# A change to a kernel

A Trainium2 kernel in raw Bass. Each change is traced through the code before it is run; then its result is given, and at the end why.

## The inputs

From the reference program:

~~~python
kernel_name = 'mk_flamingo_gated_d4_seqx_r8_a27d3c'
~~~

The reference program's inputs, by name, type and shape:

~~~text
x: float32 [32, 128, 128]
ctx_1024: float32 [32, 128, 128]
mask_BxSxS2_ff0: float32 [32, 128, 128]
mask_BxS2_ik0: int32 [32, 128]
g_xattn: float32 [4]
g_ffn: float32 [4]
L0_xattn_wq: float32 [128, 128]
L0_xattn_bq: float32 [128]
L0_xattn_wk: float32 [128, 128]
L0_xattn_bk: float32 [128]
L0_xattn_wv: float32 [128, 128]
L0_xattn_bv: float32 [128]
L0_xattn_wo: float32 [128, 128]
L0_xattn_bo: float32 [128]
L0_ffn_w1: float32 [512, 128]
L0_ffn_w2: float32 [128, 512]
L1_ffn_w_gate: float32 [512, 128]
L1_ffn_w_up: float32 [512, 128]
L1_ffn_w_down: float32 [128, 512]
L2_xattn_w_q: float32 [128, 128]
L2_xattn_w_kv: float32 [128, 16]
L2_xattn_w_concat: float32 [128, 128]
L2_ffn_switch_w: float32 [128, 8]
L2_ffn_switch_b: float32 [8]
L2_ffn_w1: float32 [8, 128, 512]
L2_ffn_b1: float32 [8, 512]
L2_ffn_w2: float32 [8, 512, 128]
L2_ffn_b2: float32 [8, 128]
L3_xattn_WQ: float32 [128, 128]
L3_xattn_WK: float32 [128, 128]
L3_xattn_WV: float32 [128, 128]
L3_xattn_WO: float32 [128, 128]
L3_ffn_W_exp: float32 [128, 512]
L3_ffn_b_exp: float32 [512]
L3_ffn_up_weights: float32 [9, 256, 2, 2]
L3_ffn_up_bias: float32 [512]
L3_ffn_down_weights: float32 [9, 256, 2, 2]
L3_ffn_W_con: float32 [512, 128]
L3_ffn_b_con: float32 [128]
L3_ffn_down_bias: float32 [128]
~~~

## The kernel

This version passes the check below. Parts that the changes do not touch are left out, as marked.

~~~python
from contextlib import ExitStack
import concourse.bass as bass
from concourse import mybir
ALU = mybir.AluOpType
ACT = mybir.ActivationFunctionType
AX = mybir.AxisListType
F32 = mybir.dt.float32
BF16 = mybir.dt.bfloat16
F16 = mybir.dt.float16
I32 = mybir.dt.int32
P = 128
NT = 32
NH, DH = 16, 8
NG, HG = 4, 4
NPART = 3
HR = 32
QT = 4
NQ = NT // QT
NP = NT // 2
HID = 512
NC = HID // P
NE = 8
NS = NT + NE
GC = 8
STAGES = 9
EPS = 1e-5
MAGIC = 1.5 * 2.0 ** 23
HALF_ZERO = 1536.0
TO_HALF = MAGIC + 0x6600
QMAX = 127.0
NEG = -1e9
SCORE_SCALE = DH ** -0.5
L1_SCALE = P ** -0.5
LOOP_FROM = 4
LAST_PHASE = "F3"
ORDER = ["L0", "F0", "L1", "F1", "L2", "F2", "L3", "F3"]
def gated_layers(nc, A, out, q_scratch, v_scratch, o_scratch, slot_in, slot_out):
    phases = ORDER[:ORDER.index(LAST_PHASE) + 1]
    ctx = ExitStack()
    with ctx:
        def sb(name, shape, dt=F32):
            return ctx.enter_context(nc.sbuf_tensor(name, shape, dt))
        def sem(name):
            return ctx.enter_context(nc.semaphore(name))
        bank_pair = [ctx.enter_context(nc.psum_tensor(f"bank{2 * i}{2 * i + 1}", [P, 2, 512], F32)) for i in range(4)]
# ... lines 46 to 121 left out
        ctx_one = sb("ctx_one", [P, 2, P])
        xn_quad = sb("xn_quad", [P, QT, P])
        xnT_quad = sb("xnT_quad", [P, QT * P])
        head_of = sb("head_of", [P, NH])
        one_head = sb("one_head", [P, HG])
        max_row = sb("max_row", [P, HG])
        VALS = 2 * QT
        VW = 32
# ... lines 130 to 143 left out
        hidT_bf = hid_bf_space[:, 2 * HID:4 * HID].rearrange("p (b f) -> p b f", b=2)
        xq = o_heads_space[:, :].rearrange("p (n d) -> p n d", d=P)
        xqT_bf = sb("xqT_bf", [P, 2, 2 * P], BF16)
        bit_hid = hid_space.rearrange("p (n f) -> p n f", f=HID)
        bit_gate = q_one[:, 1, 0:2, :].rearrange("p n f -> p (n f)").rearrange("p (n f) -> p n f", f=HID)
        bit_hidT = hid_bf_space[:, 4 * HID:8 * HID].rearrange("p (b f) -> p b f", b=2)
        small = sb("small", [P, 2, 20])
        route_m = sb("route_m", [P, 3, NT])
        expert_no = sb("expert_no", [P, NE])
# ... lines 153 to 163 left out
        def shared_name(name):
            phase, _, signal = name.partition("_")
            if phase in ("F0", "F1"):
                return "bit_" + signal, (phase == "F1" and signal != "hm") * NT
            return name, 0
        def S(name):
            name = shared_name(name)[0]
            if name not in s:
                s[name] = sem(name)
            return s[name]
        def wait(eng, name, value):
            if not isinstance(value, int) or value > 0:
                eng.wait_ge(S(name), value + shared_name(name)[1])
                if not isinstance(value, int) and eng.engine in (nc.sync.engine, nc.gpsimd.engine):
                    eng.sem_inc(S("sp_passed" if eng.engine == nc.sync.engine else "pool_passed"), 1)
        def up_to(value, most):
            return min(value, most) if isinstance(value, int) else value
        def live(u, n=NT):
            return not isinstance(u, int) or 0 <= u < n
        def each_tile(eng, body, lead=1, tail=1, n=NT, loop_from=LOOP_FROM):
            for t in range(-lead, loop_from):
                body(t, t % 2)
            loop_to = n - max(2, 2 * ((lead + 1) // 2))
            with eng.Fori(loop_from, loop_to - 1, 2) as i:
                body(i, 0)
                body(i + 1, 1)
            for t in range(loop_to, n + tail):
                body(t, t % 2)
        def tile_of(buf, t):
            return buf[:, bass.ds(t * P, P)]
        def column(buf, t):
            return buf[:, bass.ds(t, 1)]
        def over_blocks(ap, n):
            return ap.unsqueeze(1).broadcast_to([ap.shape[0], n, ap.shape[1]])
        ATT = {"L0": dict(number=0, gate=0, lag=4), "L2": dict(number=1, gate=2, lag=2),
               "L3": dict(number=2, gate=3, lag=2)}
        STATS_BEFORE = {"L0": 1, "L2": 5, "L3": 7}
        X_LEAD = 10
        def iterations(lag):
            return range(-X_LEAD, NT + lag)
        def quad(t, lead):
            return (t + lead) // QT if (t + lead) % QT == 0 and 0 <= t + lead < NT else None
        def past(eng, name, n):
            if n > 0:
                eng.wait_ge(S(name), n)
        def bit_pairs(layer):
            return NP if layer == "F1" else 0
        def low_halves(ap):
            return ap.bitcast(F16).rearrange("p (f two) -> p two f", two=2)[:, 0, :]
        SET_IDENT, SET_VALS = 5, 9
        block = ctx.enter_context(nc.Block())
        @block.sync
        def _(sp):
# ... lines 217 to 230 left out
            def l0_rows():
                for t in iterations(ATT["L0"]["lag"]):
# ... lines 233 to 245 left out
                    if c is not None:
                        past(sp, "t_xt", c)
                        sp.dma_start(xn_quad[:, :, :].rearrange("i j (h d) -> i (j h) d", d=DH),
                                     q_scratch[QT * c:QT * c + QT].rearrange("u h i d -> i (u h) d")
                                     ).then_inc(S(f"L0_q{c % 2}"), 16)
# ... lines 251 to 272 left out
            sp.dma_start(moe_w2[:, :, :, :].rearrange("p e c d -> p (e c) d"),
                         A["L2_ffn_w2"].rearrange("e (c p) d -> p (e c) d", p=P)).then_inc(S("w_exp"), 16)
            if "F1" in phases:
                sp.wait_ge(S("wq_ready"), 2)
                for i, name in enumerate(("L1_ffn_w_gate", "L1_ffn_w_up")):
# ... lines 278 to 284 left out
            if "F2" in phases:
# ... lines 286 to 299 left out
                each_tile(sp, slots, lead=2, n=NS // 2)
            done = {"L0": "L0_res", "F0": "F0_res", "L1": "L1_res", "F1": "F1_res", "L2": "L2_res",
                    "F2": "B_res", "L3": "L3_res", "F3": "F3_res"}[LAST_PHASE]
            before = 0
            if LAST_PHASE in ("L0", "L2", "L3"):
                done, before = "t_res", NT * ATT[LAST_PHASE]["number"]
            def store(t, p):
                u = t - 1
                if live(u):
                    wait(sp, done, u + 1 + before)
                    sp.dma_start(out[bass.ds(u, 1)].rearrange("u s d -> (u s) d"),
                                 tile_of(x, u)).then_inc(S("stored"), 16)
# ... lines 312 to 314 left out
        def _(pool):
            n_set = 0
            def const(ins):
                nonlocal n_set
                n_set += 1
                ins.then_inc(S("pool_set"), 1)
            def settle():
                pool.wait_ge(S("pool_set"), n_set)
# ... lines 323 to 332 left out
            settle()
            const(pool.memset(vals[:, :, :, DH:DH + 1], 1.0))
            const(pool.memset(nmax_parts[:, :, :], 0.0))
            const(pool.memset(ones_bf[:, :], 1.0))
            settle()
            assert n_set == SET_VALS
            pool.memset(future_add, 0.0).then_inc(S("fut"), 1)
            pool.wait_ge(S("fut"), 1)
            pool.affine_select(out=future_add, in_=future_add, compare_op=ALU.is_ge, fill=NEG,
                               base=0, pattern=[[-1, P]], channel_multiplier=1).then_inc(S("fut"), 1)
            pool.wait_ge(S("fut"), 2)
            pool.tensor_copy(future_bf[:, :], future_add).then_inc(S("fut"), 1)
            pool.memset(zeros[:, :], 0.0).then_inc(S("zero_set"), 1)
            pool.iota(slot_no[:, :], [[1, NS]], base=0, channel_multiplier=0,
                      allow_small_or_imprecise_dtypes=True).then_inc(S("fut"), 1)
            pool.affine_select(out=earlier[:, :], in_=ones[:, :], compare_op=ALU.is_gt, fill=0.0,
                               base=0, pattern=[[1, P]], channel_multiplier=-1).then_inc(S("fut"), 1)
            pool.iota(expert_no[:, :], [[1, NE]], base=0, channel_multiplier=0,
                      allow_small_or_imprecise_dtypes=True).then_inc(S("fut"), 1)
            def keep_ctxT(t, p):
                if live(t + 2):
                    wait(pool, "a_cs", t + 3)
                    pool.tensor_copy(tile_of(contextT, t + 2), oT[:, p, :]).then_inc(S("a_ctxT"), 1)
            each_tile(pool, keep_ctxT, lead=2)
            pool.wait_ge(S("bo"), 1)
            pool.wait_ge(S("a_xn"), NT)
            pool.tensor_tensor(x[:, :].rearrange("p (t d) -> p t d", d=P),
                               x[:, :].rearrange("p (t d) -> p t d", d=P), over_blocks(bo_row[:, :], NT),
                               ALU.add).then_inc(S("x_bo"), 1)
            def butterfly_weights(n):
                src = A["L3_ffn_up_weights"][n] if n < STAGES else A["L3_ffn_down_weights"][2 * STAGES - 1 - n]
                pool.dma_start(bf_w[:, n % 2, :],
                               src.rearrange("k i j -> (k i j)").unsqueeze(0).broadcast_to([P, 1024])
                               ).then_inc(S(f"bf_in{n % 2}"), 16)
            def butterfly(n):
                up = n < STAGES
                k = n if up else 2 * STAGES - 1 - n
                w_n = 2 ** k
                src, dst = n % 2, (n + 1) % 2
                pool.wait_ge(S(f"bf_in{n % 2}"), 16 * (n // 2 + 1))
                wv = bf_w[:, n % 2, :].rearrange("p (n s c) -> p c n s", s=w_n, c=4)
                if up:
                    m = 2
                    def half(buf, i):
                        return buf.rearrange("p m (n two s) -> p two m n s", two=2, s=w_n)[:, i]
                    def tmp(i):
                        return bf_t[:, i, :].rearrange("p (m n s) -> p m n s", m=m, s=w_n)
                    def wgt(c):
                        return wv[:, c].unsqueeze(1).broadcast_to([P, m, HID // 2 // w_n, w_n])
                    a_in, b_in = half(bf_up[:, src], 0), half(bf_up[:, src], 1)
                    a_out, b_out = half(bf_up[:, dst], 0), half(bf_up[:, dst], 1)
                    order = (0, 1, 2, 3)
                else:
                    src, dst = (n - STAGES) % 2, (n - STAGES + 1) % 2
                    def half(buf, i):
                        return buf.rearrange("p (n two s) -> p two n s", two=2, s=w_n)[:, i]
                    def tmp(i):
                        return bf_t[:, i, 0:HID // 2].rearrange("p (n s) -> p n s", s=w_n)
                    def wgt(c):
                        return wv[:, c]
                    a_in, b_in = half(bf_dn[:, src], 0), half(bf_dn[:, src], 1)
                    a_out, b_out = half(bf_dn[:, dst], 0), half(bf_dn[:, dst], 1)
                    order = (0, 2, 1, 3)
                for i, (c, d) in enumerate(zip(order, (a_in, b_in, a_in, b_in))):
                    last = pool.tensor_tensor(tmp(i), d, wgt(c), ALU.mult)
                    last.then_inc(S("bf_step"), 1)
                step = 6 * n + 4
                pool.wait_ge(S("bf_step"), step)
                pool.tensor_tensor(a_out, tmp(0), tmp(1), ALU.add).then_inc(S("bf_step"), 1)
                pool.tensor_tensor(b_out, tmp(2), tmp(3), ALU.add).then_inc(S("bf_step"), 1)
                step = 6 * n + 6
                pool.wait_ge(S("bf_step"), step)
                pool.sem_inc(S("bf_used"), 1)
                if n + 2 < 2 * STAGES:
                    butterfly_weights(n + 2)
            if "F3" in phases:
                pool.wait_ge(S("w_f3"), 16 * 2)
                pool.wait_ge(S("con_T"), 1)
                pool.wait_ge(S("wq_ready"), 5)
                butterfly_weights(0)
                butterfly_weights(1)
            if "F2" in phases:
                pool.wait_ge(S("zeroed"), 16)
                pool.wait_ge(S("R_dest"), 1)
                for t in range(NT):
                    pool.indirect_dma_start(
                        out=slot_in, out_offset=bass.IndirectOffsetOnAxis(ap=dest_int[:, t:t + 1], axis=0),
                        in_=shared[:, t * P:(t + 1) * P], in_offset=None).then_inc(S("scattered"), 16)
                if "F3" in phases:
                    for n in range(STAGES):
                        butterfly(n)
                pool.wait_ge(S("scattered"), 16 * NT)
                pool.wait_ge(S("G_out"), 16 * (NS // 2))
                for t in range(NT):
                    pool.indirect_dma_start(
                        out=shared[:, t * P:(t + 1) * P], out_offset=None, in_=slot_out,
                        in_offset=bass.IndirectOffsetOnAxis(ap=dest_int[:, t:t + 1], axis=0)
                    ).then_inc(S(f"gathered_{t // GC}"), 16)
            if "F3" in phases:
                for n in range(STAGES, 2 * STAGES):
                    butterfly(n)
        @block.scalar
        def _(act):
            def row(name):
                return A[name].unsqueeze(0).broadcast_to([P, A[name].shape[0]])
            act.dma_start(gates[:, 0:4], row("g_xattn")).then_inc(S("gates_in"), 16)
            act.dma_start(gates[:, 4:8], row("g_ffn")).then_inc(S("gates_in"), 16)
            act.dma_start(bq_row[:, :], row("L0_xattn_bq")).then_inc(S("bias_in"), 16)
            act.dma_start(bv_row[:, :], row("L0_xattn_bv")).then_inc(S("bias_in"), 16)
            act.dma_start(bo_row[:, :], row("L0_xattn_bo")).then_inc(S("bias_in"), 16)
            act.dma_start(bk_row[:, :], row("L0_xattn_bk")).then_inc(S("bias_in"), 16)
            act.dma_start(quant_src[:, 0, :].rearrange("p (c d) -> p c d", d=P),
                          A["L0_ffn_w1"].rearrange("(c p) d -> p c d", p=P)).then_inc(S("w_f0"), 16)
            act.dma_start(quant_src[:, 2, :], A["L0_ffn_w2"]).then_inc(S("w_f0"), 16)
            act.dma_start(l2_wq[:, :], A["L2_xattn_w_q"]).then_inc(S("w_att"), 16)
            for i in range(2):
                act.dma_start(l2_wkv[:, i, :].rearrange("p (h d) -> p h d", d=DH),
                              A["L2_xattn_w_kv"][:, i * DH:(i + 1) * DH].unsqueeze(1).broadcast_to([P, NH, DH])
                              ).then_inc(S("w_att"), 16)
            act.dma_start(l2_wo[:, :], A["L2_xattn_w_concat"]).then_inc(S("w_att"), 16)
            act.dma_start(l3_wq[:, :], A["L3_xattn_WQ"]).then_inc(S("w_att"), 16)
            act.dma_start(l3_wkv[:, 0, :], A["L3_xattn_WK"]).then_inc(S("w_att"), 16)
            act.dma_start(l3_wkv[:, 1, :], A["L3_xattn_WV"]).then_inc(S("w_att"), 16)
            act.dma_start(l3_wo[:, :], A["L3_xattn_WO"]).then_inc(S("w_att"), 16)
            act.dma_start(switch_w[:, :], A["L2_ffn_switch_w"]).then_inc(S("w_moe"), 16)
            act.dma_start(switch_b[:, :], row("L2_ffn_switch_b")).then_inc(S("w_moe"), 16)
            act.dma_start(moe_b1n[:, :], A["L2_ffn_b1"].rearrange("e (c p) -> (e c) p", p=P)).then_inc(S("w_moe"), 16)
            act.dma_start(moe_b2_rows[:, :], A["L2_ffn_b2"].rearrange("e d -> (e d)").unsqueeze(0).broadcast_to([P, NE * P])
                          ).then_inc(S("w_moe"), 16)
            act.dma_start(con_nat[:, :, :], A["L3_ffn_W_con"].rearrange("(c p) d -> p c d", p=P)).then_inc(S("w_con"), 16)
            act.dma_start(con_bias[:, 0, :], row("L3_ffn_b_con")).then_inc(S("w_con"), 16)
            act.dma_start(con_bias[:, 1, :], row("L3_ffn_down_bias")).then_inc(S("w_con"), 16)
            act.dma_start(up_row[:, :], A["L3_ffn_up_bias"].unsqueeze(0)).then_inc(S("w_con"), 16)
            act.dma_start(bf_up[:, 0, 0, :], A["L3_ffn_W_exp"]).then_inc(S("w_f3"), 16)
            act.dma_start(bf_up[:, 0, 1, :], row("L3_ffn_b_exp")).then_inc(S("w_f3"), 16)
            act.dma_start(mask_nat[:, :], A["mask_BxS2_ik0"]).then_inc(S("keep_in"), 16)
            act.wait_ge(S("gates_in"), 32)
            act.activation(tgate[:, :], gates[:, :], ACT.Tanh).then_inc(S("tgate"), 1)
            def root(n):
                act.wait_ge(S("var"), n)
                act.activation(var_a[:, :], var_b[:, :], ACT.Sqrt).then_inc(S("std"), 1)
            root(1)
            def l0a(t, p):
                if live(t + 2):
                    wait(act, "a_xt", t + 3)
                    wait(act, "a_qp", t + 1)
                    act.activation(xnT[:, p, :], bank[p][:, 0:P], ACT.Copy).then_inc(S("a_xe"), 1)
            each_tile(act, l0a, lead=2)
            def attention(layer):
                number, own, lag = ATT[layer]["number"], layer != "L0", ATT[layer]["lag"]
                tiles, quads = number * NT, number * NQ
                own_quads = quads - NQ
                if own:
                    act.wait_ge(S("norm"), STATS_BEFORE[layer])
                else:
                    act.wait_ge(S("one_head"), 1)
                def exponentials(u, g):
                    act.wait_ge(S("t_s2"), 2 * (tiles + u) + g + 1)
                    past(act, "t_pv", 2 * (tiles + u - 1) + g + 1)
                    act.activation(probs[:, 2 * g:2 * g + 2, :, :].rearrange("k g i q -> k (g i q)"),
                                   bank_pair[1][:, :, :].rearrange("k g f -> k (g f)"),
                                   ACT.Exp).then_inc(S("t_ex"), 1)
                def one_head_keys(c, i):
                    if i == 0:
                        past(act, "t_s1", 2 * (tiles + QT * (c - 1)))
                        act.wait_ge(S("t_kn"), quads + c + 1)
                    act.activation(k_one[:, c % 2, i, :], k_all[:, c % 2, :], ACT.Copy, scale=one_head[:, i:i + 1]
                                   ).then_inc(S("t_k1"), 1)
                def one_head_queries(c, i):
                    if i == 2:
                        past(act, "t_s2", 2 * (tiles + QT * (c - 1)))
                        act.wait_ge(S("t_qa"), quads + c + 1)
                    act.activation(q_one[:, c % 2, i, :], q_all[:, c % 2, :], ACT.Copy, scale=one_head[:, i:i + 1]
                                   ).then_inc(S("t_q1"), 1)
                for t in iterations(lag):
# ... lines 508 to 537 left out
                    if own and live(u):
                        past(act, "t_xt", quads + u // QT)
                        act.activation(xn_quad[:, u % QT, :], x[:, u * P:(u + 1) * P], ACT.Identity,
                                       bias=shift[:, u:u + 1], scale=rstd[:, u:u + 1]).then_inc(S("t_xn"), 1)
                    c = quad(t, 6)
# ... lines 543 to 558 left out
            attention("L0")
            def bit_ffn(layer, gated):
                pairs = bit_pairs(layer)
                act.wait_ge(S("norm"), 4 if gated else 2)
                for j in range(-5, NP):
                    u = j + 3
                    if live(u, NP):
                        for r in range(2):
                            act.wait_ge(S("bit_hp"), 2 * (pairs + u) + r + 1)
                            if gated:
                                past(act, "bit_hm", 2 * (u - 1) + r + 1)
                                g = act.activation(bit_gate[:, r, :], bank[2 * r], ACT.Silu,
                                                   scale=small[:, u % 2, 12 + r:13 + r])
                            else:
                                past(act, "bit_ht", pairs + u - 1)
                                g = act.activation(bit_hid[:, 2 * (u % 2) + r, :], bank[2 * (u % 2) + r], ACT.Gelu,
                                                   scale=small[:, u % 2, 12 + r:13 + r])
                            g.then_inc(S("bit_ge"), 1)
                    u = j + 5
                    if live(u, NP):
                        past(act, "bit_qx", pairs + u - 1)
                        for n in (2 * u, 2 * u + 1):
                            m = act.activation(xn_quad[:, n % 4, :], tile_of(x, n), ACT.Identity,
                                               bias=shift[:, n:n + 1], scale=rstd[:, n:n + 1])
                        m.then_inc(S("bit_xn"), 1)
                    u = j + 4
                    if live(u, NP):
                        act.wait_ge(S("bit_xt"), pairs + u + 1)
                        past(act, "bit_hp", 2 * (pairs + u - 1))
                        act.activation(xqT_bf[:, u % 2, :], bank[6].bitcast(F16)[:, 0:2 * P], ACT.Copy,
                                       bias=-HALF_ZERO).then_inc(S("bit_xe"), 1)
                    v = j + 2
                    if live(v, NP):
                        act.wait_ge(S("bit_ht"), pairs + v + 1)
                        past(act, "bit_yp", pairs + v - 1)
                        act.activation(bit_hidT[:, v % 2, :], bank[4 + v % 2].bitcast(F16)[:, 0:2 * HID], ACT.Copy,
                                       bias=-HALF_ZERO).then_inc(S("bit_he"), 1)
            if "F0" in phases:
                root(2)
                bit_ffn("F0", False)
            if "L1" in phases:
                root(3)
                def l1(t, p):
# ... lines 602 to 605 left out
                    if live(t + 1):
# ... lines 607 to 609 left out
                        act.activation(hid2[:, 1 - p, 0:P], hid[:, 1 - p, 0:P], ACT.Exp,
                                       bias=small[:, 1 - p, 0:1],
                                       accum_out=small[:, 1 - p, 1:2]).then_inc(S("L1_ex"), 1)
                    if live(t):
                        wait(act, "L1_tp", t + 1)
                        wait(act, "L1_pv", t - 1)
                        act.activation(oT[:, p, :], bank[4 + p][:, 0:P], ACT.Copy).then_inc(S("L1_te"), 1)
                each_tile(act, l1, lead=3)
            if "F1" in phases:
                root(4)
                bit_ffn("F1", True)
            if "L2" in phases:
                root(5)
# ... lines 623 to 625 left out
                def route(t, p):
                    if live(t + 1):
                        wait(act, "R_xt", t + 2)
                        wait(act, "R_lp", t)
                        act.activation(xnT[:, 1 - p, :], bank[1 - p][:, 0:P], ACT.Copy).then_inc(S("R_xe"), 1)
# ... lines 631 to 657 left out
                def f3(t, p):
                    if live(t + 2):
                        wait(act, "F3_xt", t + 3)
                        wait(act, "F3_hp", t + 1)
                        act.activation(xnT[:, p, :], bank[4 + p][:, 0:P], ACT.Copy).then_inc(S("F3_xe"), 1)
                    if live(t + 1):
                        wait(act, "F3_hp", t + 2)
                        wait(act, "F3_yp", t)
                        for c in range(NC):
                            g = act.activation(hid[:, 1 - p, c * P:(c + 1) * P], bank[1 - p][:, c * P:(c + 1) * P],
                                               ACT.Gelu, bias=up_bias[:, c:c + 1])
                        g.then_inc(S("F3_ge"), 1)
                each_tile(act, f3, lead=2)
        @block.tensor
        def _(pe):
# ... lines 673 to 701 left out
            each_tile(pe, l0a, lead=2)
            def attention(layer):
                number, own = ATT[layer]["number"], layer != "L0"
                lag, masked = ATT[layer]["lag"], layer == "L3"
                tiles, quads = number * NT, number * NQ
                own_tiles, own_quads = tiles - NT, quads - NQ
                pe.wait_ge(S("pool_set"), SET_VALS)
                pe.wait_ge(S("fut"), 6)
                if own:
                    pe.wait_ge(S("w_att"), 16 * 8)
                    pe.wait_ge(S("stats"), NT * STATS_BEFORE[layer])
                    if masked:
                        pe.wait_ge(S("keep_diag"), 1)
# ... lines 715 to 717 left out
                wq, wk, wv, wo = {
                    "L0": (None, l0_T[:, 1, :], None, l0_T[:, 3, :]),
                    "L2": (l2_wq[:, :], l2_wkv[:, 0, :], l2_wkv[:, 1, :], l2_wo[:, :]),
                    "L3": (l3_wq[:, :], l3_wkv[:, 0, :], l3_wkv[:, 1, :], l3_wo[:, :])}[layer]
                def group(buf, u, g):
                    at = slice(u % QT * P, u % QT * P + P)
                    rows = slice(HR * g, HR * g + HR)
                    return buf[rows, u // QT % 2, at] if len(buf.shape) == 3 else buf[rows, u // QT % 2, :, at]
# ... lines 726 to 773 left out
                for t in iterations(lag):
# ... lines 775 to 801 left out
                    if c is not None:
# ... lines 803 to 808 left out
                        for j in range(QT):
                            m = pe.transpose(bank[5][:, j * P:(j + 1) * P], xn_quad[:, j, :], ident[:, :])
                        m.then_inc(S("t_xt"), 1)
                    c = quad(t, 5)
# ... lines 813 to 845 left out
            attention("L0")
            def bit_ffn(layer, gated):
                for i in (0, 1, 2):
                    if i == 1 and not gated:
                        continue
                    n = {("F0", 0): 1, ("F0", 2): 2, ("F1", 0): 3, ("F1", 1): 4, ("F1", 2): 5}[layer, i]
                    pe.wait_ge(S("wq_ready"), n)
                    for c in range(NC):
# ... lines 854 to 856 left out
                pe.wait_ge(S("wqT_out"), 2 if not gated else 5)
                pairs = bit_pairs(layer)
                for j in range(-4, NP):
                    u = j + 3
                    if live(u, NP):
                        pe.wait_ge(S("bit_xe"), pairs + u + 1)
                        for r in range(2):
                            xT = xqT_bf[:, u % 2, r * P:(r + 1) * P]
# ... lines 865 to 868 left out
                            else:
                                past(pe, "bit_ge", 2 * (pairs + u - 2) + r + 1)
                                m = pe.matmul(bank[2 * (u % 2) + r], xT, ffn_wT[:, 0, :], start=True, stop=True)
                            m.then_inc(S("bit_hp"), 1)
                    v = j + 1
                    if live(v, NP):
                        pe.wait_ge(S("bit_he"), pairs + v + 1)
                        past(pe, "bit_res", 2 * (pairs + v))
                        for r in range(2):
                            for c in range(NC):
# ... lines 879 to 882 left out
                    u = j + 4
                    if live(u, NP):
                        pe.wait_ge(S("bit_qx"), pairs + u + 1)
                        past(pe, "bit_xe", pairs + u)
                        for r in range(2):
                            m = pe.transpose(bank[6].bitcast(F16)[:, r * P:(r + 1) * P],
                                             low_halves(xq[:, 2 * (u % 2) + r, :]), ident_half[:, :])
                        m.then_inc(S("bit_xt"), 1)
                    v = j + 2
                    if live(v, NP):
                        pe.wait_ge(S("bit_hq"), pairs + v + 1)
                        past(pe, "bit_he", pairs + v - 1)
                        for r in range(2):
                            for c in range(NC):
# ... lines 897 to 900 left out
                        m.then_inc(S("bit_ht"), 1)
            if "F0" in phases:
                pe.wait_ge(S("wsum"), 1)
                pe.matmul(bank[7][:, 0:3], mean_mat[:, :], quant_sum[:, 0:3], start=True,
                          stop=True).then_inc(S("wmean"), 1)
                bit_ffn("F0", False)
            if "L1" in phases:
                def l1(t, p):
# ... lines 909 to 926 left out
                each_tile(pe, l1, lead=3)
            if "F1" in phases:
                pe.wait_ge(S("wsum"), 2)
                pe.matmul(bank[7][:, 0:3], mean_mat[:, :], quant_sum[:, 0:3], start=True,
                          stop=True).then_inc(S("wmean"), 1)
                bit_ffn("F1", True)
            if "L2" in phases:
                attention("L2")
            if "F2" in phases:
                def route(t, p):
                    if live(t + 1):
                        wait(pe, "R_xn", t + 2)
                        wait(pe, "R_xe", t)
                        pe.transpose(bank[1 - p][:, 0:P], xn[:, 1 - p, :], ident[:, :]).then_inc(S("R_xt"), 1)
                    if live(t):
                        wait(pe, "R_xe", t + 1)
                        wait(pe, "R_lg", t - 1)
                        pe.matmul(bank[2 + p][:, 0:NE], xnT[:, p, :], switch_w[:, :], start=True,
                                  stop=True).then_inc(S("R_lp"), 1)
# ... lines 946 to 1021 left out
        def _(dve):
            n_link = 0
            def link(ins):
                nonlocal n_link
                n_link += 1
                ins.then_inc(S("dve_link"), 1)
                dve.wait_ge(S("dve_link"), n_link)
            n_step = 0
            def step(ins):
                nonlocal n_step
                n_step += 1
                ins.then_inc(S("bit_step"), 1)
                return n_step
            def tile_stats(u):
                if isinstance(u, int):
                    dve.bn_stats(stats[:, u, :], x[:, u * P:(u + 1) * P]).then_inc(S("stats"), 1)
                    return
                dve.bn_stats(stats[:, bass.ds(u, 1), :].rearrange("p u s -> p (u s)"), tile_of(x, u)
                             ).then_inc(S("stats"), 1)
            def norm_stats(n, scale_by_keep=False):
# ... lines 1042 to 1048 left out
                link(dve.tensor_scalar(var_b[:, :], var_b[:, :], EPS, None, ALU.add))
                dve.sem_inc(S("var"), 1)
                link(dve.tensor_tensor(mean[:, :], stats[:, :, 1], stats[:, :, 4], ALU.add))
                link(dve.tensor_scalar(mean[:, :], mean[:, :], 0.5, None, ALU.mult))
                dve.wait_ge(S("std"), n)
                link(dve.reciprocal(rstd[:, :], var_a[:, :]))
                if scale_by_keep:
                    link(dve.tensor_tensor(rstd[:, :], rstd[:, :], keep[:, :], ALU.mult))
                link(dve.scalar_tensor_tensor(out=shift[:, :], in0=mean[:, :], scalar=-1.0, in1=rstd[:, :],
                                              op0=ALU.mult, op1=ALU.mult))
                dve.sem_inc(S("norm"), 1)
            def normed(dst, u, name):
                dve.tensor_scalar(dst, tile_of(x, u), column(mean, u), column(rstd, u), ALU.subtract,
                                  ALU.mult).then_inc(S(name), 1)
# ... lines 1063 to 1070 left out
            link(dve.tensor_reduce(max_row[:, :], head_of[:, :].rearrange("p (i g) -> p i g", i=HG), AX.X, ALU.add))
            dve.sem_inc(S("one_head"), 1)
            dve.wait_ge(S("wT"), 1)
            link(dve.tensor_copy(l0_T[:, :, :].rearrange("i n o -> i (n o)"), bank[7][:, :]))
# ... lines 1075 to 1084 left out
            link(dve.tensor_scalar(keep[:, :], bank[5][:, P:P + NT], 0.0, None, ALU.is_equal))
            dve.sem_inc(S("wT_out"), 1)
            dve.wait_ge(S("bias_in"), 64)
            dve.wait_ge(S("tgate"), 1)
# ... lines 1089 to 1107 left out
            each_tile(dve, l0a, lead=3)
            def attention(layer):
                number, own = ATT[layer]["number"], layer != "L0"
                lag, gate = ATT[layer]["lag"], ATT[layer]["gate"]
                tiles, quads = number * NT, number * NQ
                def maxima(u, g):
                    order = 1 - g
                    dve.wait_ge(S("t_s1"), 2 * (tiles + u) + order + 1)
                    dve.tensor_reduce(nmax[:, u % 2, 0, :].rearrange("q (g i) -> q g i", i=HG)[:, 2 * g:2 * g + 2, :],
                                      bank_pair[0][:, :, :].rearrange("q g (i k) -> q g i k", i=HG), AX.X, ALU.max,
                                      negate=True).then_inc(S("t_mx"), 1)
                def one_head_queries(c, i):
                    if i == 0:
                        past(dve, "t_s2", 2 * (tiles + QT * (c - 1)))
                        dve.wait_ge(S("t_qa"), quads + c + 1)
                    dve.tensor_scalar(q_one[:, c % 2, i, :], q_all[:, c % 2, :], one_head[:, i:i + 1], None, ALU.mult
                                      ).then_inc(S("t_q1_dve"), 1)
                def maxima_in_parts(u):
                    done = 4 * (tiles + u)
                    whole, left = nmax[:, u % 2, 0, :], nmax[:, u % 2, 1, :]
                    rows = nmax_parts[:, u % 2, :].rearrange("q (g n i) -> q g n i", g=NG, i=HG)
                    part = [rows[:, :, n, :] for n in range(NPART)]
                    def by_group(ap):
                        return ap.rearrange("q (g i) -> q g i", i=HG)
                    dve.wait_ge(S("t_mx"), 2 * (tiles + u + 1))
                    past(dve, "t_mt", tiles + u - 1)
                    dve.tensor_copy(part[0], by_group(whole)).then_inc(S("t_na"), 1)
                    dve.wait_ge(S("t_na"), done + 1)
                    dve.tensor_tensor(by_group(left), by_group(whole), part[0], ALU.subtract).then_inc(S("t_na"), 1)
                    dve.wait_ge(S("t_na"), done + 2)
                    dve.tensor_copy(part[1], by_group(left)).then_inc(S("t_na"), 1)
                    dve.wait_ge(S("t_na"), done + 3)
                    dve.tensor_tensor(part[2], by_group(left), part[1], ALU.subtract).then_inc(S("t_na"), 1)
                for t in iterations(lag):
# ... lines 1142 to 1174 left out
                    if live(u):
                        sums = bank[6][:, 0:2 * P].rearrange("q (h c) -> q h c", h=NH)
                        dve.wait_ge(S("t_ut"), tiles + u + 1)
                        past(dve, "t_on", tiles + u)
                        link(dve.reciprocal(o_inv[:, :], sums[:, :, DH]))
                        if own:
                            past(dve, "t_ot", tiles + u - 1)
                        elif u >= 2:
                            dve.wait_ge(S(f"L0_oo{u % 2}"), 16 * (u // 2))
                        dve.tensor_tensor(o_tok[:, u % 2, :].rearrange("q (h d) -> q h d", d=DH), sums[:, :, 0:DH],
                                          o_inv[:, :].unsqueeze(2).broadcast_to([P, NH, DH]), ALU.mult
                                          ).then_inc(S("t_on"), 1)
                    if live(t + 2):
                        maxima_in_parts(t + 2)
            attention("L0")
            def quantised_weights(which, n_sum):
                for i in which:
                    link(dve.tensor_reduce(quant_sum[:, i:i + 1], quant_src[:, i, :], AX.X, ALU.add,
                                           apply_absolute_value=True))
                dve.sem_inc(S("wsum"), 1)
                dve.wait_ge(S("wmean"), n_sum)
                link(dve.tensor_scalar(quant_scale[:, :], bank[7][:, 0:3], EPS, None, ALU.max))
                link(dve.reciprocal(quant_inv[:, :], quant_scale[:, :]))
                for i in which:
                    link(dve.tensor_scalar(quant_tmp[:, i, :], quant_src[:, i, :], quant_inv[:, i:i + 1], MAGIC,
                                           ALU.mult, ALU.add))
                    link(dve.tensor_scalar(quant_tmp[:, i, :], quant_tmp[:, i, :], MAGIC, 1.0, ALU.subtract,
                                           ALU.min))
                    dve.tensor_scalar(quant_bf[:, i, :], quant_tmp[:, i, :], -1.0, None,
                                      ALU.max).then_inc(S("wq_ready"), 1)
            def bit_ffn(layer, gated, gate):
                base = 0 if not gated else 2
                for k, i in enumerate((0, 1, 2) if gated else (0, 2)):
                    dve.wait_ge(S("wqT"), base + k + 1)
                    dve.tensor_copy(ffn_wT[:, i, :], bank[i][:, :].bitcast(BF16)[:, 0:HID]).then_inc(S("wqT_out"), 1)
                for col, i in enumerate((0, 0, 2, 2, 1)):
                    if i == 2:
                        link(dve.tensor_scalar(ffn_sw[:, col:col + 1], quant_scale[:, i:i + 1], tgate[:, gate:gate + 1],
                                               None, ALU.mult))
                    else:
                        link(dve.tensor_copy(ffn_sw[:, col:col + 1], quant_scale[:, i:i + 1]))
                pairs = bit_pairs(layer)
                for j in range(-4, NP):
                    u, v = j + 4, j + 2
                    a, b = live(u, NP), live(v, NP)
                    top, whole, inv, scale = (small[:, j % 2, i:i + 4] for i in (0, 4, 8, 12))
                    cols = slice(0 if a else 2, 4 if b else 2)
                    if a:
                        dve.wait_ge(S("bit_xn"), pairs + u + 1)
                        s_top = step(dve.tensor_reduce(top[:, 0:2], xn_quad[:, 2 * (u % 2):2 * (u % 2) + 2, :], AX.X,
                                                       ALU.max, apply_absolute_value=True))
                    if live(j, NP):
                        dve.wait_ge(S("bit_yp"), pairs + j + 1)
                        for r in range(2):
                            dve.scalar_tensor_tensor(out=tile_of(x, 2 * j + r), in0=bank[7][:, r * P:(r + 1) * P],
                                                     scalar=scale[:, 2 + r:3 + r], in1=tile_of(x, 2 * j + r),
                                                     op0=ALU.mult, op1=ALU.add).then_inc(S("bit_res"), 1)
                    if b and gated:
                        past(dve, "bit_ht", pairs + v - 1)
                        for r in range(2):
                            dve.wait_ge(S("bit_ge"), 2 * (pairs + v) + r + 1)
                            dve.scalar_tensor_tensor(out=bit_hid[:, 2 * (v % 2) + r, :], in0=bank[2 * r + 1],
                                                     scalar=small[:, j % 2, 16 + r:17 + r], in1=bit_gate[:, r, :],
                                                     op0=ALU.mult, op1=ALU.mult).then_inc(S("bit_hm"), 1)
                    if b:
                        if gated:
                            dve.wait_ge(S("bit_hm"), 2 * v + 2)
                        else:
                            dve.wait_ge(S("bit_ge"), 2 * (pairs + v) + 2)
                        s_top = step(dve.tensor_reduce(top[:, 2:4], bit_hid[:, 2 * (v % 2):2 * (v % 2) + 2, :], AX.X,
                                                       ALU.max, apply_absolute_value=True))
                    if live(j, NP):
                        dve.wait_ge(S("bit_res"), 2 * (pairs + j) + 1)
                        tile_stats(2 * j)
                    if a or b:
                        dve.wait_ge(S("bit_step"), s_top)
                        s_whole = step(dve.tensor_scalar(whole[:, cols], top[:, cols], EPS, 1.0 / QMAX, ALU.max,
                                                         ALU.mult))
                    if live(j, NP):
                        dve.wait_ge(S("bit_res"), 2 * (pairs + j) + 2)
                        tile_stats(2 * j + 1)
                    if a or b:
                        dve.wait_ge(S("bit_step"), s_whole)
                        s_inv = step(dve.reciprocal(inv[:, cols], whole[:, cols]))
                        dve.tensor_tensor(scale[:, cols], ffn_sw[:, cols], whole[:, cols], ALU.mult)
                        if a and gated:
                            dve.tensor_scalar(small[:, j % 2, 16:18], whole[:, 0:2], ffn_sw[:, 4:5], None, ALU.mult)
                        dve.wait_ge(S("bit_step"), s_inv)
                    if a:
                        past(dve, "bit_xt", pairs + u - 1)
                        for r in range(2):
                            n = 2 * (u % 2) + r
                            m = dve.tensor_scalar(xq[:, n, :], xn_quad[:, n, :], inv[:, r:r + 1], TO_HALF, ALU.mult,
                                                  ALU.add)
                        m.then_inc(S("bit_qx"), 1)
                    if b:
                        for r in range(2):
                            n = 2 * (v % 2) + r
                            m = dve.tensor_scalar(bit_hid[:, n, :], bit_hid[:, n, :], inv[:, 2 + r:3 + r], TO_HALF,
                                                  ALU.mult, ALU.add)
                        m.then_inc(S("bit_hq"), 1)
            if "F0" in phases:
                dve.wait_ge(S("w_f0"), 32)
                link(dve.memset(quant_sum[:, :], 0.0))
                quantised_weights((0, 2), 1)
                norm_stats(2)
                bit_ffn("F0", False, 4)
            if "L1" in phases:
                norm_stats(3)
                def l1(t, p):
                    if live(t + 4):
                        wait(dve, "L1_xt", t + 3)
                        normed(xn[:, p, :], t + 4, "L1_xn")
                    if live(t + 2):
                        wait(dve, "L1_sp", t + 3)
                        wait(dve, "L1_ex", t + 1)
                        dve.scalar_tensor_tensor(out=hid[:, p, 0:P], in0=bank[2 + p][:, 0:P], scalar=L1_SCALE,
                                                 in1=tile_of(add_mask, t + 2), op0=ALU.mult,
                                                 op1=ALU.add).then_inc(S("L1_sm"), 1)
                    if live(t):
                        wait(dve, "L1_ex", t + 1)
                        dve.reciprocal(small[:, p, 2:3], small[:, p, 1:2]).then_inc(S("L1_r"), 1)
                    if live(t + 2):
                        wait(dve, "L1_sm", t + 3)
                        dve.tensor_reduce(small[:, p, 0:1], hid[:, p, 0:P], AX.X, ALU.max,
                                          negate=True).then_inc(S("L1_nm"), 1)
                    if live(t):
                        wait(dve, "L1_r", 2 * t + 1)
                        dve.tensor_scalar(small[:, p, 3:4], small[:, p, 2:3], tgate[:, 1:2], None,
                                          ALU.mult).then_inc(S("L1_r"), 1)
                    if live(t - 1):
                        wait(dve, "L1_r", 2 * t)
                        wait(dve, "L1_pv", t)
                        dve.scalar_tensor_tensor(out=tile_of(x, t - 1), in0=bank[7 - p][:, 0:P],
                                                 scalar=small[:, 1 - p, 3:4], in1=tile_of(x, t - 1), op0=ALU.mult,
                                                 op1=ALU.add).then_inc(S("L1_res"), 1)
                    if live(t - 2):
                        wait(dve, "L1_res", t - 1)
                        tile_stats(t - 2)
                dve.wait_ge(S("mask_in"), 16)
                each_tile(dve, l1, lead=4, tail=2)
            if "F1" in phases:
                dve.wait_ge(S("w_f1"), 48)
                quantised_weights((0, 1, 2), 2)
                norm_stats(4)
                bit_ffn("F1", True, 5)
            if "L2" in phases:
                norm_stats(5)
                attention("L2")
            if "F2" in phases:
                norm_stats(6)
                def route(t, p):
                    if live(t + 2):
                        wait(dve, "R_xt", t + 1)
                        wait(dve, "R_xd", t + 1)
                        normed(xn[:, p, :], t + 2, "R_xn")
                    if live(t + 1):
                        wait(dve, "R_xn", t + 2)
                        dve.tensor_copy(tile_of(shared, t + 1), xn[:, 1 - p, :]).then_inc(S("R_xd"), 1)
                    if live(t):
                        wait(dve, "R_lp", t + 1)
                        dve.tensor_tensor(logits[:, bass.ds(t, 1), :].rearrange("p u e -> p (u e)"),
                                          bank[2 + p][:, 0:NE], switch_b[:, :], ALU.add).then_inc(S("R_lg"), 1)
                each_tile(dve, route, lead=2)
                dve.wait_ge(S("R_lg"), NT)
                def by_tile(i):
                    return route_m[:, i, :].unsqueeze(2).broadcast_to([P, NT, NE])
                def by_expert(ap):
                    return over_blocks(ap, NT)
                link(dve.tensor_reduce(route_m[:, 0, :], logits[:, :, :], AX.X, ALU.max))
                link(dve.tensor_tensor(route_b[:, :, :], logits[:, :, :], by_tile(0), ALU.subtract))
                dve.sem_inc(S("R_sub"), 1)
                dve.wait_ge(S("R_exp"), 1)
                link(dve.tensor_reduce(route_m[:, 1, :], route_a[:, :, :], AX.X, ALU.add))
                link(dve.reciprocal(route_m[:, 2, :], route_m[:, 1, :]))
                link(dve.tensor_scalar(route_a[:, :, :], route_b[:, :, :], 0.0, float(NE), ALU.is_lt, ALU.mult))
                link(dve.tensor_tensor(route_a[:, :, :], route_a[:, :, :], by_expert(expert_no[:, :]), ALU.add))
                link(dve.tensor_reduce(route_m[:, 0, :], route_a[:, :, :], AX.X, ALU.min))
                link(dve.tensor_tensor(route_b[:, :, :], by_expert(expert_no[:, :]), by_tile(0), ALU.is_equal))
                dve.sem_inc(S("R_hot"), 1)
                link(dve.tensor_scalar(gate[:, :], route_m[:, 2, :], tgate[:, 6:7], None, ALU.mult))
                dve.wait_ge(S("R_rank"), 1)
# ... lines 1357 to 1410 left out
                if "L3" in phases:
                    dve.wait_ge(S("G_hp"), NS)
                    dve.wait_ge(S("fut"), 6)
                    link(dve.tensor_tensor(keep_diag, over_blocks(ident[:, :], NT),
                                           keep[:, :].unsqueeze(2).broadcast_to([P, NT, P]), ALU.mult))
                    dve.sem_inc(S("keep_diag"), 1)
                for c in range(NT // GC):
                    dve.wait_ge(S(f"gathered_{c}"), 16 * GC)
# ... lines 1419 to 1428 left out
            if "F3" in phases:
                norm_stats(8)
                dve.wait_ge(S("bf_used"), 2 * STAGES)
                link(dve.tensor_tensor(up_row[:, :], up_row[:, :], bf_up[0:1, STAGES % 2, 1, :], ALU.add))
                dve.sem_inc(S("up_row"), 1)
                dve.wait_ge(S("wT"), 6)
                link(dve.tensor_copy(w_down[:, :, :].rearrange("p c d -> p (c d)"), bank[0]))
                link(dve.tensor_copy(up_bias[:, :], bank[1][:, 0:NC]))
                dve.sem_inc(S("f3_bias"), 1)
                link(dve.tensor_tensor(con_bias[:, 0, :], con_bias[:, 0, :], con_bias[:, 1, :], ALU.add))
                link(dve.tensor_scalar(con_bias[:, 0, :], con_bias[:, 0, :], tgate[:, 7:8], None, ALU.mult))
                def f3(t, p):
                    if live(t + 3):
                        wait(dve, "F3_xt", t + 2)
                        normed(xn[:, 1 - p, :], t + 3, "F3_xn")
                    if live(t):
                        dve.tensor_tensor(tile_of(x, t), tile_of(x, t), con_bias[:, 0, :],
                                          ALU.add).then_inc(S("F3_b"), 1)
                        wait(dve, "F3_b", t + 1)
                        wait(dve, "F3_yp", t + 1)
                        dve.scalar_tensor_tensor(out=tile_of(x, t), in0=bank[2 + p][:, 0:P],
                                                 scalar=tgate[:, 7:8], in1=tile_of(x, t), op0=ALU.mult,
                                                 op1=ALU.add).then_inc(S("F3_res"), 1)
                each_tile(dve, f3, lead=3)
def kernel(**inputs):
# ... lines 1454 to 1459 left out
    for name, a in inputs.items():
        a = _np.ascontiguousarray(a)
        arrays[f"in_{name}_dram"] = a
        args[name] = nc.dram_tensor(f"in_{name}_dram", a.shape, _mybir.dt.from_np(a.dtype), kind="ExternalInput").ap()
    out = nc.dram_tensor("out_0_dram", (NT, P, P), F32, kind="ExternalOutput").ap()
    slots = [nc.dram_tensor(f"slot_{n}", (NS * P, P), F32).ap() for n in ("in", "out")]
    scratch = [nc.dram_tensor(f"{n}_scratch", (NT, NH, P, DH), F32).ap() for n in "qvo"]
# ... lines 1467 to 1470 left out
~~~

## The check

Each version is built for the chip and then run in the instruction-level simulator with its race detector on. The run must end, and the outputs must be finite and agree with the reference within bounds. A version can fail by a data race, a semaphore race, a deadlock, NaN or inf, wrong values, a read of memory that it has not written, or a refusal by the build. The simulator fills memory that was never written with NaN and refuses most reads of bytes that still belong to an earlier tile. The race detector takes semaphore waits and drains, with what follows from them, as order. Queue order serves between TensorE's matmuls and transposes, except in the row-tile case below; on another engine it does not order a compute instruction's write after an earlier compute instruction's read, whatever the distance. It also counts as data races, when nothing orders them, two engines on one PSUM bank and 32-partition quadrant, reads included; two matmuls from different row tiles of one tiling mode into one bank and quadrant; and two Pool instructions in which different Q7 cores both read or both write the same 16 partitions, the cores being counted from each operand's start partition. A wait on an engine's compute instruction covers its earlier compute instructions. Most reads of SBUF or PSUM bytes last written under another tensor's name are refused, padding included.

## Change 1, to the kernel above

~~~diff
--- before.py
+++ after.py
@@ -405,6 +405,18 @@
                 pool.sem_inc(S("bf_used"), 1)
                 if n + 2 < 2 * STAGES:
                     butterfly_weights(n + 2)
+            def quantised_tokens(layer):
+                pairs = bit_pairs(layer)
+                for u in range(NP):
+                    pool.wait_ge(S("bit_inv"), pairs + u + 1)
+                    past(pool, "bit_xt", pairs + u - 1)
+                    for r in range(2):
+                        n = 2 * (u % 2) + r
+                        m = pool.tensor_scalar(xq[:, n, :], xn_quad[:, n, :], small[:, u % 2, 8 + r:9 + r], TO_HALF,
+                                               ALU.mult, ALU.add)
+                    m.then_inc(S("bit_qx"), 1)
+            quantised_tokens("F0")
+            quantised_tokens("F1")
             if "F3" in phases:
                 pool.wait_ge(S("w_f3"), 16 * 2)
                 pool.wait_ge(S("con_T"), 1)
@@ -1255,18 +1267,15 @@
                         tile_stats(2 * j + 1)
                     if a or b:
                         dve.wait_ge(S("bit_step"), s_whole)
+                        if a:
+                            past(dve, "bit_qx", pairs + u - 1)
                         s_inv = step(dve.reciprocal(inv[:, cols], whole[:, cols]))
                         dve.tensor_tensor(scale[:, cols], ffn_sw[:, cols], whole[:, cols], ALU.mult)
                         if a and gated:
                             dve.tensor_scalar(small[:, j % 2, 16:18], whole[:, 0:2], ffn_sw[:, 4:5], None, ALU.mult)
                         dve.wait_ge(S("bit_step"), s_inv)
-                    if a:
-                        past(dve, "bit_xt", pairs + u - 1)
-                        for r in range(2):
-                            n = 2 * (u % 2) + r
-                            m = dve.tensor_scalar(xq[:, n, :], xn_quad[:, n, :], inv[:, r:r + 1], TO_HALF, ALU.mult,
-                                                  ALU.add)
-                        m.then_inc(S("bit_qx"), 1)
+                        if a:
+                            dve.sem_inc(S("bit_inv"), 1)
                     if b:
                         for r in range(2):
                             n = 2 * (v % 2) + r
~~~

### Trace

1. Hunks in order.
   - Pool gains `quantised_tokens(layer)`, run for "F0" then "F1". It waits `bit_inv` and `bit_xt`, reads `xn_quad` and `small[:, u % 2, 8 + r:9 + r]`, writes `xq`, and increments `bit_qx`.
   - DVE gains `past(dve, "bit_qx", pairs + u - 1)` before the reciprocal that writes `inv`.
   - DVE loses its `xq` block, with the `bit_xt` wait and the `bit_qx` increment. In its place comes `dve.sem_inc(S("bit_inv"), 1)` after `dve.wait_ge(S("bit_step"), s_inv)`.

2. Indices. DVE has `u = j + 4`, so `j % 2 == u % 2`. `inv` is `small[:, j % 2, 8:12]`, so columns 8 and 9 are what the removed `inv[:, r:r + 1]` named. `n = 2 * (u % 2) + r` is unchanged. `pairs` is 0 for F0 and 16 for F1, and `bit_inv` counts 1..16 and then 17..32. The name `bit_inv` starts with neither F0 nor F1, so `shared_name` leaves it alone. Only DVE increments it and only Pool waits on it, so the counts agree.

3. Legality on Pool. All operands are in SBUF, start at partition 0, and take an fp32 [P, 1] scalar. The memory rule in the Trainium skill (PSUM) bars GpSimd only from PSUM. Successive Pool instructions start at the same partition, so each Q7 core keeps its own 16 partitions. This closes.

4. Does Pool read complete data? ACT writes `xn_quad` and increments `bit_xn`. DVE waits `bit_xn >= pairs + u + 1`, reduces, and waits `bit_step` through the reciprocal before `bit_inv`. The ACT writes and the `inv` write are therefore both ordered before Pool's read, closed by `dve.wait_ge(S("bit_step"), s_inv)`.

5. Overwrites.
   - `xn_quad`: ACT at u waits `bit_qx >= pairs + u - 1`, so Pool has finished pair u-2. Pool's own `bit_inv` wait also carries DVE's reduce of that pair.
   - `inv`: at u = 2 DVE waits `bit_qx >= 1`, at u = 15 `>= 14`, and at F1 u = 0 `>= 15`. Each covers the previous user of that half. In the tail `cols` is 2:4, which misses columns 8 and 9.
   - `xq`: Pool waits `bit_xt >= pairs + u - 1`, so PE has read pair u-2.
   - First use of the `o_heads_space` bytes: `bit_inv` comes after DVE finished L0 and `norm_stats`. Parts of both are left out, so what they cover is not decided here.

6. Can it stall? DVE at u needs Pool's pair u-2, which needs `bit_inv` from two iterations back and `bit_xt` of pair u-4. PE gives that after `bit_qx` of u-4 and the `bit_xe` before it. No cycle appears. The later Pool work (`w_f3`, `zeroed`, the butterflies) serves F2 and F3, so placing the loop ahead of it blocks nothing printed that F0 or F1 waits on.

7. What else did `bit_qx` from DVE carry? Between the reciprocal and the removed block stands `dve.tensor_tensor(scale[:, cols], ffn_sw[:, cols], whole[:, cols], ALU.mult)`, with no increment of its own. ACT reads that result: `act.activation(bit_hid[...], ..., ACT.Gelu, scale=small[:, u % 2, 12 + r:13 + r])`. Before, `bit_qx` came from a later DVE engine instruction, so waiting on it covered the scale write. The chain was `bit_qx`, `bit_xt`, `bit_xe`, `bit_hp`, Gelu.

8. What does the chain carry now? `bit_qx` comes from Pool after `bit_inv`. `bit_inv` follows a wait on `s_inv`, the reciprocal's step, and the reciprocal is issued before the scale write. The wait covers the reciprocal and earlier work, not the `tensor_tensor` after it. Does the `sem_inc` itself cover that write? The Trainium skill (PSUM) says a semaphore increment that is a sequencer instruction can fire once prior instructions are dispatched, before they complete, so by itself it is no completion signal for them. The kernel's other `dve.sem_inc` calls follow a `link` that waits for the last write. So this chain does not order the scale write.

9. Does another path order it, in a middle trip? ACT at j = 5 runs Gelu for u = 8. At j = 4 it waited `bit_ht >= 7` for v = 6, which PE gives after `bit_hq >= 7`. DVE signals that in its iteration j = 4, whose u is also 8, from an engine instruction after the scale write. Closed by the `bit_hq` increment for every u >= 2.

10. The first trips of F0.
    - DVE j = -4 has u = 0, v = -2, `b` false, so no `bit_hq`. It issues the reciprocal, the scale write, the wait on the reciprocal, then `bit_inv` = 1.
    - Pool makes `bit_qx` = 1. PE transposes (`bit_xt` = 1) and ACT copies at j = -4 (`bit_xe` = 1).
    - PE at j = -3 runs the matmuls (`bit_hp` = 1, 2) before its transpose of u = 1. ACT at j = -3 runs Gelu for u = 0, reading `small[:, 0, 12]`.
    - `bit_inv` = 2 would cover the u = 0 write, since its `bit_step` wait is on a later DVE instruction. PE waits for `bit_qx` = 2 only after those matmuls, so Gelu for u = 0 does not depend on it. No ACT wait reaches the scale write.

11. For u = 1, DVE j = -3 has v = -1, again no `bit_hq`. ACT's Gelu at j = -2 follows `bit_xt` = 2 only, which carries the reciprocal and not the second scale write. F1's Silu has the same gap for its first two pairs.

12. Other readers of the uncovered writes. Columns 16 and 17 and `scale[:, 2:4]` are read by DVE itself two iterations later, after later `bit_step` waits. The overwrite of `scale[:, 0:2]` follows `bit_ge`, or `bit_hm` when gated. These close.

13. Forecast: counts, indices and buffer reuse hold. The first fault is DVE's write of `small[:, 0, 12:14]` against ACT's Gelu read for pair 0 of F0. Nothing orders the two on any schedule, whether or not the write happens to finish first. A data race is expected there.

Verdict before the run: it fails with a data race (chance of passing: 8 in 100).

### Result

The version failed with a data race.

~~~text
RaceCondition: Single-core race (core 0)
READ(small) without proper synchronization with prior op WRITE(small) which is DVE instruction #619, but this READ is only synchronized with DVE instructions through #618.
Prior Instruction I-14703 : DVE TensorTensor out=[dt.float32@small_set+12:[[40, 128], [1, 2]]] in=[dt.float32@ffn_sw_set:[[5, 128], [1, 2]], dt.float32@small_set+4:[[40, 128], [1, 2]]] op=AluOpType.mult 
Current Instruction I-1592 : ACT Activation wait:S[bit_hp]>=1 out=[dt.float32@q_one_set:[[4096, 128], [1, 512]]] in=[dt.float32@bank01_set:[[1024, 128], [1, 512]], 0, dt.float32@small_set+12:[[40, 128], [1, 1]], 0] func=ActivationFunctionType.Gelu  update:S[bit_ge]++1
~~~

## Trying a fix

Steps 7 to 11 found it. The unsynchronised write, DVE #619, is the `TensorTensor` into `small` columns 12 and 13; `bit_inv` proves only the reciprocal, hence "through #618". The Gelu waiting for `bit_hp` >= 1 is pair 0's. A repair must put that write before the instruction whose `bit_step` DVE awaits.

~~~diff
--- before.py
+++ after.py
@@ -1270,8 +1270,8 @@
                         if a:
                             past(dve, "bit_qx", pairs + u - 1)
-                        s_inv = step(dve.reciprocal(inv[:, cols], whole[:, cols]))
                         dve.tensor_tensor(scale[:, cols], ffn_sw[:, cols], whole[:, cols], ALU.mult)
                         if a and gated:
                             dve.tensor_scalar(small[:, j % 2, 16:18], whole[:, 0:2], ffn_sw[:, 4:5], None, ALU.mult)
+                        s_inv = step(dve.reciprocal(inv[:, cols], whole[:, cols]))
                         dve.wait_ge(S("bit_step"), s_inv)
                         if a:
~~~

With the reciprocal last, the wait for `s_inv` covers the scale write and the gated write of columns 16 and 17, so `bit_inv` carries both through Pool and PE to Gelu and Silu. All three read `whole`, already awaited through `s_whole`, and no step count changes. The earlier scale write still follows `bit_ge` or `bit_hm`. The remaining risk is a second fault in the Pool loop or in left-out uses of `o_heads_space`; none shows in the printed lines. Chance of passing: 88 in 100.

The patched version passed the check.

The run confirms that the patched order passes the check in simulation; it was not run on a chip. It tests both moves together, so the gated write's move is not proven alone. The patch cures the fault and keeps the quantisation of `xq` on Pool. `bit_inv` now also waits for the scale write, and in F1 for columns 16 and 17. The try's "must" is too strict: the order of the instructions could stay if DVE counted the last of these writes with `step` as well and waited for that count before `bit_inv` (not run).

## Why change 1 failed

The check's rule decides: a wait on an engine's compute instruction covers its earlier compute instructions, not later ones. The Trainium skill (PSUM) adds that a sequencer instruction's increment can fire while earlier work is still in flight, so without a wait or a drain behind that work it is no completion signal. Before the change, a DVE `tensor_scalar` issued after the scale write raised `bit_qx`, which protected ACT's read.

On a chip nothing orders the write before the read either, so a stale scale is possible. The Pool, PE and ACT steps between make it unlikely (not run).

The trace in hindsight. The trace's forecast was right; steps 7, 8 and 10 decided it.

Step 11's last sentence is false in part: in F1 only pair 0 has the gap. Silu of pair 1 waits for `bit_hm` >= 1, which a DVE instruction of j = -2 raises, after the scale write of j = -3. Step 12's conclusion stands, but for pair 15 its reason fails: DVE has no `bit_step` wait at j = 14, and the `bit_res` waits there order the write of `scale[:, 2:4]`. Recounted: `bit_inv` runs to 16 and then 32, and `bit_qx >= 14` at u = 15 and `>= 15` at F1's u = 0 both stand.

Step 5 left the first use of `o_heads_space` undecided because lines are left out; the patched version keeps the same Pool writes and passes, so the check accepts them. Step 6's finding of no cycle is borne out likewise, since that run ended. Step 11's gaps for pair 1 of F0 and pair 0 of F1 were not reported by a run of their own, but the patch reorders those trips too.

To carry over. When a signal moves from one engine to another, list every earlier write and read of the old engine that waits on it covered, and check for each that the new signal follows its completion or that another wait still orders it before the access that depends on it, above all in the first trips, where later signals do not yet help.
